# A change to a kernel

A Trainium2 kernel in Tile for eight cores. Each change is traced through the code before it is run; then its result is given, and at the end why.

## The inputs

From the reference program:

~~~python
kernel_name = 'mk_adj_resnorm_d4_adj_r2_b1cbf4'
~~~

The reference program's inputs, by name, type and shape, before any split over the cores:

~~~text
x: bfloat16 [8, 1024, 128]
adj: bfloat16 [1024, 1024]
L0_gnn_W: bfloat16 [128, 128]
L0_gnn_b_lin: bfloat16 [128]
L0_gnn_b: bfloat16 [128]
L1_gnn_W1: bfloat16 [256, 128]
L1_gnn_b1: bfloat16 [256]
L1_gnn_g1: bfloat16 [256]
L1_gnn_be1: bfloat16 [256]
L1_gnn_W2: bfloat16 [128, 256]
L1_gnn_b2: bfloat16 [128]
L1_gnn_g2: bfloat16 [128]
L1_gnn_be2: bfloat16 [128]
L2_gnn_W: bfloat16 [3, 128, 128]
L2_gnn_bias: bfloat16 [128]
L3_gnn_W: bfloat16 [128, 128]
L3_gnn_a: bfloat16 [256, 1]
~~~

## The kernel

This version passes the check below.

~~~python
from contextlib import ExitStack
from concourse import bass, mybir
from concourse.libnrt import PhysicalAddress, logical_to_physical_core_id
from concourse.replica_groups import get_dma_mask_from_physical
F32 = mybir.dt.float32
BF16 = mybir.dt.bfloat16
ACT = mybir.ActivationFunctionType
ALU = mybir.AluOpType
AX = mybir.AxisListType
N_CORES = 8
GROUPS = [list(range(N_CORES))]
NB = 8
S_BOUND = 40.0
def input_shard_spec():
    return {"x": (("core_a", "core_b", "hbm"), None, None)}
def _row(ap):
    return ap.rearrange("(o p) -> o p", o=1)
def kernel(tc, ins, outs):
    nc = tc.nc
    out = outs[0]
    V, S, T, G = nc.vector, nc.scalar, nc.tensor, nc.gpsimd
    with ExitStack() as es:
        sb = es.enter_context(tc.sbuf_pool(name="sb", bufs=1))
        wk = es.enter_context(tc.sbuf_pool(name="wk", bufs=3))
        ps = es.enter_context(tc.tile_pool(name="ps", bufs=1, space=bass.MemoryType.PSUM))
        def rsq(dst, var):
            S.activation(dst, var, ACT.Ln, bias=epsc[:])
            S.activation(dst, dst, ACT.Exp, scale=-0.5)
        def sbt(name, shape, dt=BF16):
            return sb.tile(shape, dt, name=name)
        def bank(name, b, shape, dt=F32):
            return ps.tile(shape, dt, name=name, offset=b * 2048)
        adjT = sbt("adjT", [128, NB, NB, 128])
        drec = sbt("drec", [128, NB, 129], F32)
        rec1 = sbt("rec1", [128, NB, 2, 3], F32)
        rec2 = sbt("rec2", [128, NB, 1, 3], F32)
        es.enter_context(tc.manual_schedule())
        S.preload_act_table_set("natural_log_exp_and_others")
        cc_scope = tc.collective(replica_groups=GROUPS, shared_outs=[adjT[:], drec[:], rec1[:], rec2[:]], sems=4)
        cc = cc_scope.__enter__()
        onesb = sbt("onesb", [128, 128])
        V.memset(onesb[:], 1.0)
        ident = sbt("ident", [128, 128])
        G.affine_select(out=ident[:], in_=onesb[:], compare_op=ALU.is_equal, fill=0.0, base=0, pattern=[[-1, 128]], channel_multiplier=1)
        epsc = sbt("epsc", [128, 1], F32)
        V.memset(epsc[:], 1e-5)
        nonesb = sbt("nonesb", [128, 128])
        V.memset(nonesb[:], -1.0)
        xs = sbt("xs", [128, NB, 128])
        nc.sync.dma_start(out=xs[:], in_=ins["x"][0].rearrange("(j p) c -> p j c", p=128))
        w0 = sbt("w0", [128, 128])
        nc.scalar.dma_start(out=w0[:], in_=ins["L0_gnn_W"][:, :])
        brow = sbt("brow", [1, 2, 128])
        blc = sbt("blc", [128, 1])
        nc.scalar.dma_start(out=blc[:], in_=ins["L0_gnn_b_lin"][:].rearrange("(p o) -> p o", o=1))
        adjn = sbt("adjn", [128, NB, 1024])
        adjo = sbt("adjo", [128, 1024])
        pid = nc.sync.partition_id()
        pid_g = G.partition_id()
        nc.sync.dma_start(out=adjn[:, 0, :], in_=ins["adj"][0:128, :])
        nc.sync.dma_start(out=adjo[:], in_=ins["adj"][bass.ds(pid * 128, 128), :])
        dgo = sbt("dgo", [128, 128])
        nc.sync.dma_start(out=dgo[:], in_=ins["adj"][bass.ds(pid * 128, 128), bass.ds(pid * 128, 128)])
        for q in range(1, 8):
            nc.sync.dma_start(out=adjn[:, q, :], in_=ins["adj"][q * 128:(q + 1) * 128, :])
        nc.scalar.dma_start(out=brow[:, 0, :], in_=_row(ins["L0_gnn_b_lin"][:]))
        nc.scalar.dma_start(out=brow[:, 1, :], in_=_row(ins["L0_gnn_b"][:]))
        b2col = sbt("b2col", [128, 1])
        nc.sync.dma_start(out=b2col[:], in_=ins["L2_gnn_bias"][:].rearrange("(p o) -> p o", o=1))
        w1n = sbt("w1n", [128, 2, 128])
        nc.sync.dma_start(out=w1n[:], in_=ins["L1_gnn_W1"][:, :].rearrange("(k p) d -> p k d", p=128))
        w2n = sbt("w2n", [128, 256])
        nc.sync.dma_start(out=w2n[:], in_=ins["L1_gnn_W2"][:, :])
        w3 = sbt("w3", [128, 128])
        nc.sync.dma_start(out=w3[:], in_=ins["L3_gnn_W"][:, :])
        a12 = sbt("a12", [128, 2])
        nc.sync.dma_start(out=a12[:], in_=ins["L3_gnn_a"][:, :].rearrange("(k p) o -> p (k o)", p=128))
        wl2 = sbt("wl2", [128, 3, 128])
        nc.sync.dma_start(out=wl2[:], in_=ins["L2_gnn_W"][:, :, :].rearrange("k f o -> f k o"))
        gcols = sbt("gcols", [128, 6])
        for nm, k, o in (("L1_gnn_g1", 2, 0), ("L1_gnn_be1", 2, 2), ("L1_gnn_g2", 1, 4), ("L1_gnn_be2", 1, 5)):
            nc.sync.dma_start(out=gcols[:, o:o + k], in_=ins[nm][:].rearrange("(k p) -> p k", p=128))
        cmat = sbt("cmat", [128, 128])
        G.tensor_scalar(cmat[:], ident[:], -1.0 / 128, None, ALU.add)
        identf = sbt("identf", [128, 128], F32)
        G.tensor_copy(identf[:], ident[:])
        onesf = sbt("onesf", [1, 128], F32)
        G.memset(onesf[:], 1.0)
        umask = sbt("umask", [128, 128])
        lmask = sbt("lmask", [128, 128])
        G.affine_select(out=umask[:], in_=onesb[:], compare_op=ALU.is_gt, fill=0.0, base=0, pattern=[[-1, 128]], channel_multiplier=1)
        G.affine_select(out=lmask[:], in_=onesb[:], compare_op=ALU.is_gt, fill=0.0, base=0, pattern=[[1, 128]], channel_multiplier=-1)
        selp = sbt("selp", [128, 2, 2, 128])
        for t in range(2):
            for h in range(2):
                G.affine_select(out=selp[:, t, h, :], in_=onesb[:], compare_op=ALU.is_equal, fill=0.0, base=128 * h - t, pattern=[[-2, 128]], channel_multiplier=1)
        st1 = sbt("st1", [128, 4, 6], F32)
        snd1 = sbt("snd1", [128, 2, 3], F32)
        snd2 = sbt("snd2", [128, 1, 3], F32)
        G.memset(snd1[:, :, 0:1], 1.0)
        G.memset(snd2[:, :, 0:1], 1.0)
        G.memset(st1[:, 3, 0:1], 512.0)
        warm = bank("warm", 7, [128, 4, 128])
        for i in range(8):
            T.matmul(warm[:], onesb[:], onesb[:].rearrange("p (a b) -> p a b", a=1).broadcast_to([128, 4, 128]), start=True, stop=True)
        xT = sbt("xT", [128, 1024])
        pt = bank("pt_x", 4, [128, NB, 128], BF16)
        for j in range(NB):
            T.transpose(pt[:, j, :], xs[:, j, :], ident[:])
        blf = sbt("blf", [128, 1], F32)
        V.tensor_copy(blf[:], blc[:])
        V.tensor_copy(xT[:], pt[:].rearrange("p j c -> p (j c)"))
        hT = sbt("hT", [128, 1024])
        ph = [bank("ph%d" % q, q, [128, 512]) for q in range(2)]
        for q in range(2):
            T.matmul(ph[q][:], w0[:], xT[:, q * 512:(q + 1) * 512], start=True, stop=True)
        S.activation(hT[:, 0:512], ph[0][:], ACT.Identity, bias=blf[:])
        V.tensor_scalar(hT[:, 512:1024], ph[1][:], blf[:], None, ALU.add)
        pa = bank("pa", 5, [128, NB, 128], BF16)
        for i in range(NB):
            T.transpose(pa[:, i, :], adjo[:, i * 128:(i + 1) * 128], ident[:])
        adjTo = sbt("adjTo", [128, NB, 128])
        S.copy(adjTo[:], pa[:])
        mb = sbt("mb", [128, NB, 1024])
        def make_mb(j, eng):
            eng.tensor_scalar(mb[:, j, :], adjn[:, j, :], 1e16, -1e16, ALU.mult, ALU.add)
        pS = {}
        def score(i):
            pS[i] = bank("pS", 2 * (i % 2), [128, 1024])
            for q in range(2):
                T.matmul(pS[i][:, q * 512:(q + 1) * 512], hT[:, i * 128:(i + 1) * 128], hT[:, q * 512:(q + 1) * 512], start=True, stop=True)
        score(0)
        score(1)
        hn = sbt("hn", [128, NB, 128])
        bsum = sbt("bsum", [1, 1, 128])
        ph2 = [bank("ph2%d" % q, 6 + q, [128, 4, 128]) for q in range(2)]
        def natural(q):
            T.matmul(ph2[q][:], onesb[0:1, :], bsum[:].broadcast_to([1, 4, 128]), start=True, stop=False)
            for j in range(4):
                T.matmul(ph2[q][:, j, :], xT[:, (4 * q + j) * 128:(4 * q + j + 1) * 128], w0[:], start=False, stop=(j == 3))
        dgm = sbt("dgm", [128, 128])
        drow = sbt("drow", [1, 128], F32)
        dsnd = sbt("dsnd", [128, 129], F32)
        dD = sbt("dD", [128, NB, 128])
        gf = sbt("gf", [128, 6], F32)
        dga = sbt("dga", [128, 2, 4, 128])
        dg = {}
        def deg_pool():
            own = bass.ds(pid_g * 128, 128)
            G.tensor_tensor(dga[:, 0], adjTo[:, 0:4, :], adjTo[:, 4:8, :], ALU.add)
            G.tensor_tensor(dga[:, 1], adjn[:, 0:4, own], adjn[:, 4:8, own], ALU.add)
            G.tensor_tensor(dga[:, 0], dga[:, 0], dga[:, 1], ALU.add)
        def deg_pe():
            prs = dg[0] = bank("prs", 7, [128, 128])
            T.matmul(prs[0:1, :], nonesb[:, 0:1], dgm[:], start=True, stop=False)
            for i in range(4):
                T.matmul(prs[0:1, :], onesb[:, 0:1], dga[:, 0, i, :], start=False, stop=(i == 3))
        def deg_act():
            S.activation(drow[:], dg[0][0:1, :], ACT.Ln, bias=1.0)
            S.activation(drow[:], drow[:], ACT.Exp, scale=-0.5)
        def dinv_pe():
            pbc = dg[1] = bank("pbc", 7, [128, 129])
            T.matmul(pbc[:, 0:128], onesf[:], drow[:], start=True, stop=True)
            T.matmul(pbc[:, 128:129], drow[:], onesf[:, 0:1], start=True, stop=True)
        def dinv_send():
            S.copy(dsnd[:], dg[1][:])
            cc.remote_dma_broadcast_einops(drec[:], dsnd[:], remote_sem=cc.sems[1], repeat="R p f -> S p R f")
            cc.wait_inc(cc.sems[0], 16, acquire=[adjT[:]])
            cc.wait_inc(cc.sems[1], 16, acquire=[drec[:]])
        dinvc = drec[:, :, 128]
        x1b = sbt("x1b", [128, NB, 128])
        x1s = sbt("x1s", [128, NB, 128])
        zall = sbt("zall", [128, NB, 128], F32)
        mv = sbt("mv0", [128, NB, 2], F32)
        rs0 = sbt("rs0", [128, NB], F32)
        rsd = sbt("rsd", [128, NB], F32)
        pA = [None, None]
        sm, nmx, pr, rsum, pT, pTs, pO = {}, {}, {}, {}, {}, {}, {}
        def smax(i):
            sm[i] = wk.tile([128, 1024], F32, name="sm")
            nmx[i] = wk.tile([128, 1], F32, name="nmx")
            V.tensor_tensor_reduce(out=sm[i][:], in0=pS[i][:], in1=mb[:, i, :], scale=-1.0, scalar=3e38, op0=ALU.add, op1=ALU.min, accum_out=nmx[i][:])
        def expo(i):
            pr[i] = wk.tile([128, 1024], BF16, name="pr")
            rsum[i] = wk.tile([128, 1], F32, name="rsum")
            S.activation(pr[i][:], sm[i][:], ACT.Exp, bias=nmx[i][:], scale=-1.0, accum_out=rsum[i][:])
        def trans(i):
            pT[i] = bank("pT", {1: 6, 3: 6, 5: 6, 7: 2}.get(i, 4), [128, NB, 128], BF16)
            for m in range(NB):
                T.transpose(pT[i][:, m, :], pr[i][:, m * 128:(m + 1) * 128], ident[:])
        def evac(i):
            pTs[i] = wk.tile([128, NB, 128], BF16, name="pTs")
            if i in (1, 3):
                S.copy(pTs[i][:], pT[i][:])
            else:
                V.tensor_copy(pTs[i][:], pT[i][:])
        def pv(i):
            pO[i] = bank("pO", {4: 7, 6: 0}.get(i, 5), [128, 128])
            for m in range(NB):
                T.matmul(pO[i][:], pTs[i][:, m, :], hn[:, m, :], start=(m == 0), stop=(m == NB - 1))
        rinv, stt = {}, {}
        def recip(i):
            rinv[i] = wk.tile([128, 1], F32, name="rinv")
            V.reciprocal(rinv[i][:], rsum[i][:])
        def resid(i):
            V.scalar_tensor_tensor(zall[:, i, :], pO[i][:], rinv[i][:], xs[:, i, :], ALU.mult, ALU.add)
        def stats(i):
            stt[i] = wk.tile([128, 6], F32, name="st")
            V.bn_stats(stt[i][:], zall[:, i, :])
        def aggr(i):
            V.bn_aggr(mv[:, i, :], stt[i][:])
        def norm(a, b):
            rsq(rs0[:, a:b], mv[:, a:b, 1])
        def scaled(a, b, eng):
            eng.tensor_tensor(rsd[:, a:b], rs0[:, a:b], dinvc[:, a:b], ALU.mult)
            for j in range(a, b):
                eng.tensor_scalar(x1s[:, j, :], zall[:, j, :], mv[:, j, 0:1], rsd[:, j:j + 1], ALU.subtract, ALU.mult)
        def plain(a, b, eng):
            for j in range(a, b):
                eng.tensor_scalar(x1b[:, j, :], zall[:, j, :], mv[:, j, 0:1], rs0[:, j:j + 1], ALU.subtract, ALU.mult)
        def agg(j, q):
            own = 4 * q <= j < 4 * q + 4
            if j == 0:
                pA[q] = bank("pA%d" % q, 6 + q, [128, 512])
            T.matmul(pA[q][:], x1s[:, j, :], adjT[:, 4 * q:4 * q + 4, j, :], start=(j == 0), stop=(j == NB - 1 and not own), skip_group_check=True)
            if own:
                T.matmul(pA[q][:, (j - 4 * q) * 128:(j - 4 * q + 1) * 128], x1s[:, j, :], ident[:], start=False, stop=(j == NB - 1), skip_group_check=True)
        make_mb(0, G)
        G.tensor_tensor(bsum[:], brow[:, 0:1, :], brow[:, 1:2, :], ALU.add)
        make_mb(1, G)
        G.tensor_tensor(dgm[:], dgo[:], ident[:], ALU.mult)
        cc.remote_dma_broadcast_einops(adjT[:].rearrange("p r m n -> p r (m n)"), adjTo[:].rearrange("p m n -> p (m n)"), remote_sem=cc.sems[0], repeat="R p f -> S p R f")
        for j in range(2, 8):
            make_mb(j, G)
        def keep_warm(b, n):
            w = bank("warm", b, [128, 4, 128])
            for i in range(n):
                T.matmul(w[:], onesb[:], onesb[:].rearrange("p (a b) -> p a b", a=1).broadcast_to([128, 4, 128]), start=True, stop=True)
        wT = sbt("wT", [128, NB, 128])
        w1T, w2T, w3T, wl2T = wT[:, 0:2, :], wT[:, 2:4, :], wT[:, 4, :], wT[:, 5:8, :]
        ng = sbt("ng", [128, 2], F32)
        smax(0)
        expo(0)
        smax(1)
        natural(0)
        score(2)
        natural(1)
        expo(1)
        for q in range(2):
            S.copy(hn[:, 4 * q:4 * q + 4, :], ph2[q][:])
        deg_pool()
        for t in range(7):
            if t + 3 < NB and t:
                score(t + 3)
            if t == 5:
                dinv_pe()
            trans(t)
            if t == 4:
                deg_pe()
            if t >= 1:
                pv(t - 1)
            if t == 0:
                score(3)
            if t >= 2:
                resid(t - 2)
            if t + 2 < NB and t < 5:
                smax(t + 2)
            if t:
                expo(t + 1)
            if t == 4:
                deg_act()
            evac(t)
            if t == 4:
                smax(7)
            if t >= 2:
                stats(t - 2)
            recip(t)
            if t >= 2:
                aggr(t - 2)
            if t == 5:
                dinv_send()
                norm(0, 2)
                scaled(0, 2, G)
            elif t == 6:
                norm(2, 4)
                scaled(2, 4, G)
                G.tensor_copy(gf[:], gcols[:])
                G.tensor_scalar(ng[:], gf[:, 0:2], -1.0, None, ALU.mult)
        trans(7)
        pv(6)
        resid(5)
        evac(7)
        stats(5)
        recip(7)
        resid(6)
        aggr(5)
        stats(6)
        norm(4, 6)
        pwt = [bank("pwt", 3, [128, 2, 128], BF16)]
        for k in range(2):
            T.transpose(pwt[0][:, k, :], w1n[:, k, :], ident[:])
        S.copy(wT[:, 0:2, :], pwt[0][:, 0:2, :])
        agg(0, 0)
        agg(0, 1)
        pv(7)
        resid(7)
        aggr(6)
        stats(7)
        V.tensor_tensor(rsd[:, 4:6], rs0[:, 4:6], dinvc[:, 4:6], ALU.mult)
        aggr(7)
        norm(6, 8)
        for j in (4, 5):
            V.tensor_scalar(x1s[:, j, :], zall[:, j, :], mv[:, j, 0:1], rsd[:, j:j + 1], ALU.subtract, ALU.mult)
        scaled(6, 8, V)
        for j, q in ((1, 0), (1, 1), (2, 0), (2, 1), (3, 0), (3, 1), (4, 0), (5, 0), (4, 1), (6, 0), (7, 0), (5, 1), (6, 1), (7, 1)):
            agg(j, q)
        plain(0, 8, G)
        ag = sbt("ag", [128, 1024])
        for q in range(2):
            V.tensor_tensor(ag[:, q * 512:(q + 1) * 512].rearrange("p (r n) -> p r n", r=4), pA[q][:].rearrange("p (r n) -> p r n", r=4), drec[:, 4 * q:4 * q + 4, 0:128], ALU.mult)
        pH = [[bank("pH%d%d" % (k, q), 2 * q + k, [128, 512]) for q in range(2)] for k in range(2)]
        for q in range(2):
            for k in (1, 0):
                T.matmul(pH[k][q][:], wT[:, k, :], ag[:, q * 512:(q + 1) * 512], start=True, stop=True)
        keep_warm(6, 4)
        junk = sbt("junk", [128, 512])
        asum = sbt("asum", [128, 3], F32)
        def act_stats(dst, src):
            S.activation(junk[:], src, ACT.Identity, accum_out=asum[:, 0:1])
            S.activation(junk[:], src, ACT.Square, accum_out=asum[:, 1:2])
            S.activation(dst[:, 1:2], asum[:, 0:1], ACT.Copy, scale=1.0 / 512)
            S.activation(asum[:, 2:3], asum[:, 0:1], ACT.Square, scale=512.0 ** -0.5)
            S.activation(dst[:, 2:3], asum[:, 2:3], ACT.Identity, bias=asum[:, 1:2], scale=-1.0)
        V.bn_stats(st1[:, 0, :], pH[0][0][:])
        V.bn_stats(st1[:, 2, :], pH[1][1][:])
        V.bn_stats(st1[:, 1, :], pH[0][1][:])
        act_stats(st1[:, 3, :], pH[1][0][:])
        V.bn_aggr(snd1[:, 1, 1:3], st1[:, 2:4, :].rearrange("p a b -> p (a b)")[:, 0:9])
        V.bn_aggr(snd1[:, 0, 1:3], st1[:, 0:2, :].rearrange("p a b -> p (a b)"))
        pwt2 = bank("pwt2", 4, [128, 6, 128], BF16)
        def bn_send(snd, rec, sem):
            cc.remote_dma_broadcast_einops(rec[:].rearrange("p r k t -> p r (k t)"), snd[:].rearrange("p k t -> p (k t)"), remote_sem=sem, repeat="R p f -> S p R f")
            cc.wait_inc(sem, 16, acquire=[rec[:]])
        wa1r = sbt("wa1r", [128, 128])
        wa2 = sbt("wa2", [128, 2])
        wcc = sbt("wcc", [128, 4, 128])
        wl2c, w3c = wcc[:, 0:3, :], wcc[:, 3, :]
        b2bc = sbt("b2bc", [128, 128])
        x2r = sbt("x2r", [128, NB, 128])
        bnd = sbt("bnd", [1, 1], F32)
        flag = sbt("flag", [1, 1], mybir.dt.int32)
        dU = sbt("dU", [128, NB, 128])
        dL = sbt("dL", [128, NB, 128])
        def fill1():
            for k, src in enumerate((w2n[:, 0:128], w2n[:, 128:256], w3[:], wl2[:, 0, :], wl2[:, 1, :], wl2[:, 2, :])):
                T.transpose(pwt2[:, k, :], src, ident[:])
            S.copy(wT[:, 2:8, :], pwt2[:])
        pcc = bank("pcc", 4, [128, 4, 128])
        pwa = bank("pwa", 5, [128, 258])
        def fill2_pe():
            T.matmul(pwa[:, 256:258], wT[:, 4, :], a12[:], start=True, stop=True)
            T.matmul(pwa[:, 0:128], wT[:, 4, :], a12[:, 0:1].broadcast_to([128, 128]), start=True, stop=True)
            T.matmul(pwa[:, 128:256], b2col[:].broadcast_to([128, 128]), cmat[:], start=True, stop=True)
            for k in range(4):
                T.matmul(pcc[:, k, :], wT[:, 5 + k if k < 3 else 4, :], cmat[:], start=True, stop=True)
        def fill2_act():
            S.copy(wa2[:], pwa[:, 256:258])
            S.copy(b2bc[:], pwa[:, 128:256])
            S.copy(wa1r[:], pwa[:, 0:128])
            S.copy(wcc[:], pcc[:])
        def fill3():
            p = bank("pwn", 5, [128, 2])
            for k in range(2):
                T.matmul(p[0:1, k:k + 1], wa2[:, k:k + 1], wa2[:, k:k + 1], start=True, stop=True)
            V.tensor_reduce(out=bnd[:], in_=p[0:1, :], axis=AX.X, op=ALU.max)
            V.tensor_scalar(flag[:], bnd[:], S_BOUND * S_BOUND / 130.0, None, ALU.is_gt)
        bn_send(snd1, rec1, cc.sems[2])
        for j in range(NB):
            G.tensor_tensor(dD[:, j, :], adjn[:, j, j * 128:(j + 1) * 128], ident[:], ALU.mult)
            G.tensor_tensor(dU[:, j, :], adjT[:, j, j, :], umask[:], ALU.mult)
            G.tensor_tensor(dL[:, j, :], adjT[:, j, j, :], lmask[:], ALU.mult)
        fill1()
        fill2_pe()
        keep_warm(6, 4)
        tot1 = sbt("tot1", [128, 2, 2], F32)
        nmg1 = sbt("nmg1", [128, 2], F32)
        rst1 = sbt("rst1", [128, 2], F32)
        sc1 = sbt("sc1", [128, 2], F32)
        sh1 = sbt("sh1", [128, 2], F32)
        for k in range(2):
            V.bn_aggr(tot1[:, k, :], rec1[:, :, k, :])
        rsq(rst1[:], tot1[:, :, 1])
        V.tensor_tensor(nmg1[:], tot1[:, :, 0], ng[:], ALU.mult)
        V.tensor_tensor(sc1[:], rst1[:], gf[:, 0:2], ALU.mult)
        for k in (1, 0):
            V.scalar_tensor_tensor(sh1[:, k:k + 1], rst1[:, k:k + 1], nmg1[:, k:k + 1], gf[:, 2 + k:3 + k], ALU.mult, ALU.add)
        keep_warm(6, 3)
        hr = sbt("hr", [128, 2, 1024])
        for q in range(2):
            sl = slice(q * 512, (q + 1) * 512)
            S.activation(hr[:, 0, sl], pH[0][q][:], ACT.Relu, bias=sh1[:, 0:1], scale=sc1[:, 0:1])
            hr1 = wk.tile([128, 512], BF16, name="hr1")
            V.tensor_scalar(hr1[:], pH[1][q][:], sc1[:, 1:2], sh1[:, 1:2], ALU.mult, ALU.add)
            V.tensor_scalar(hr[:, 1, sl], hr1[:], 0.0, None, ALU.max)
        pOT = [bank("pOT%d" % q, 6 + q, [128, 512]) for q in range(2)]
        for q in range(2):
            for k in range(2):
                T.matmul(pOT[q][:], wT[:, 2 + k, :], hr[:, k, q * 512:(q + 1) * 512], start=(k == 0), stop=(k == 1))
        fill2_act()
        keep_warm(2, 4)
        V.bn_stats(st1[:, 0, :], pOT[0][:])
        V.bn_stats(st1[:, 1, :], pOT[1][:])
        V.bn_aggr(snd2[:, 0, 1:3], st1[:, 0:2, :].rearrange("p a b -> p (a b)"))
        bn_send(snd2, rec2, cc.sems[3])
        zT = sbt("zT", [128, 1024])
        nlm = sbt("nlm", [128, 1], F32)
        pZ = [bank("pZ%d" % e, e, [128, 2, 128]) for e in range(4)]
        for e in range(4):
            T.matmul(pZ[e][:], ident[:], x1b[:, 2 * e:2 * e + 2, :], start=True, stop=False)
        V.tensor_scalar(nlm[:], snd2[:, 0, 1:2], -1.0, None, ALU.mult)
        V.tensor_scalar(zT[:, 512:1024], pOT[1][:], snd2[:, 0, 1:2], None, ALU.subtract)
        S.activation(zT[:, 0:512], pOT[0][:], ACT.Identity, bias=nlm[:])
        fill3()
        keep_warm(4, 4)
        unsafe = [nc.values_load(flag[0:1, 0:1], engines=[mybir.EngineType.PE, mybir.EngineType.Activation, mybir.EngineType.DVE], min_val=0, max_val=1)]
        tot2 = sbt("tot2", [128, 2], F32)
        nmg2 = sbt("nmg2", [128, 1], F32)
        rst2 = sbt("rst2", [128, 1], F32)
        sh2 = sbt("sh2", [128, 1])
        csc = sbt("csc", [128, 128])
        V.bn_aggr(tot2[:], rec2[:, :, 0, :])
        rsq(rst2[:], tot2[:, 1:2])
        V.scalar_tensor_tensor(nmg2[:], snd2[:, 0, 1:2], tot2[:, 0:1], gf[:, 4:5], ALU.subtract, ALU.mult)
        V.tensor_scalar(csc[:], cmat[:], rst2[:], gf[:, 4:5], ALU.mult, ALU.mult)
        V.scalar_tensor_tensor(sh2[:], rst2[:], nmg2[:], gf[:, 5:6], ALU.mult, ALU.add)
        x2b = sbt("x2b", [128, NB, 128])
        def ln_half(name, q, pz, dst, mid=lambda: None):
            mvv = sbt("mv%s%d" % (name, q), [128, 4, 2], F32)
            st = sbt("st%s%d" % (name, q), [128, 2, 6], F32)
            rsv = sbt("rs%s%d" % (name, q), [128, 4], F32)
            for j in range(2):
                V.bn_stats(st[:, j, :], pz[2 * q][:, j, :])
                S.activation(junk[:, 0:128], pz[2 * q + 1][:, j, :], ACT.Square, scale=128.0 ** -0.5, accum_out=mvv[:, 2 + j, 1:2])
            for j in range(2):
                V.bn_aggr(mvv[:, j, :], st[:, j, :])
            mid()
            rsq(rsv[:], mvv[:, :, 1])
            for j in range(2):
                S.activation(dst[:, 4 * q + 2 + j, :], pz[2 * q + 1][:, j, :], ACT.Copy, scale=rsv[:, 2 + j:3 + j])
            def apply():
                for j in range(2):
                    V.tensor_scalar(dst[:, 4 * q + j, :], pz[2 * q][:, j, :], rsv[:, j:j + 1], None, ALU.mult)
            return apply
        for e in range(4):
            for j in range(2):
                T.matmul(pZ[e][:, j, :], zT[:, (2 * e + j) * 128:(2 * e + j + 1) * 128], csc[:], start=False, stop=False)
            T.matmul(pZ[e][:], sh2[:].broadcast_to([128, 128]), cmat[:].rearrange("p (a d) -> p a d", a=1).broadcast_to([128, 2, 128]), start=False, stop=True)
        keep_warm(4, 4)
        ap0 = ln_half("a", 0, pZ, x2b)
        ap1 = ln_half("a", 1, pZ, x2b)
        ap0()
        ap1()
        for j in range(NB):
            G.tensor_tensor(x2r[:, j, :], x2b[:, j, :], b2bc[:], ALU.add)
        g = [sbt("g%d" % k, [128, 1024]) for k in range(3)]
        seq = [(0, 0), (2, 0), (1, 0), (1, 1), (0, 1), (2, 1)]
        gb = {(0, 0): 4, (2, 0): 5, (1, 0): 6, (1, 1): 7, (0, 1): 2, (2, 1): 3}
        gT = [t[:].rearrange("d (c p t) -> d c t p", c=4, t=2) for t in g]
        pZ2 = [bank("pZ2%d" % e, (0, 1, 4, 5)[e], [128, 2, 128]) for e in range(4)]
        x3b = sbt("x3b", [128, NB, 128])
        def l2_g(n_):
            k, q = seq[n_]
            b0 = 4 * q
            pg = bank("pg%d%d" % (k, q), gb[(k, q)], [128, 512])
            if k == 0:
                ops = []
            elif k == 1:
                ops = [(m, b0, min(m, b0 + 4), adjT[:, b0:min(m, b0 + 4), m, :]) for m in range(NB) if min(m, b0 + 4) > b0]
            else:
                ops = [(m, max(m + 1, b0), b0 + 4, adjT[:, max(m + 1, b0):b0 + 4, m, :]) for m in range(NB) if max(m + 1, b0) < b0 + 4]
            dg = (dD, dU, dL)[k]
            ops += [(m, m, m + 1, dg[:, m, :]) for m in range(b0, b0 + 4)]
            ops.sort(key=lambda o: o[0])
            for t, (m, lo, hi, rhs) in enumerate(ops):
                T.matmul(pg[:, (lo - b0) * 128:(hi - b0) * 128], x2b[:, m, :], rhs, start=(t == 0), stop=(t == len(ops) - 1), skip_group_check=True)
            sl = slice(q * 512, (q + 1) * 512)
            if n_ % 2:
                S.copy(g[k][:, sl], pg[:])
            else:
                V.tensor_copy(g[k][:, sl], pg[:])
        def l2_z(q, mid):
            for j in range(4):
                c, t = (4 * q + j) // 2, j % 2
                for h in range(2):
                    T.matmul(pZ2[c][:, t, :], selp[:, t, h, :], x2r[:, 2 * c + h, :], start=(t == 0 and h == 0), stop=False, skip_group_check=True)
            mid()
            for k in (0, 2, 1):
                for j in range(4):
                    c, t = (4 * q + j) // 2, j % 2
                    T.matmul(pZ2[c][:, t, :], gT[k][:, c, t, :], wl2c[:, k, :], start=False, stop=(t == 1 and k == 1), skip_group_check=True)
        for n_ in range(5):
            l2_g(n_)
        l2_z(0, lambda: None)
        ap0 = ln_half("b", 0, pZ2, x3b)
        l2_g(5)
        ap0()
        x3T = sbt("x3T", [128, 1024])
        x3v = x3T[:].rearrange("p (c a t) -> p c t a", c=4, t=2)
        psc = [bank("psc%d" % q, 6 + q, [128, 4, 2]) for q in range(2)]
        ps1 = [bank("ps1%d" % q, q, [128, 512]) for q in range(2)]
        pw = [bank("pw%d" % q, 2 + q, [128, 4, 128]) for q in range(2)]
        rho = sbt("rho", [128, 1024])
        rr = sbt("rr", [128, NB], F32)
        f2 = sbt("f2", [128, NB], F32)
        whe = sbt("whe", [128, NB, 129])
        def l3_tr(q):
            b0 = 4 * q
            pt3 = bank("pt3%d" % q, 2 + q, [128, 2, 2, 128], BF16)
            for j in range(4):
                T.transpose(pt3[:, j // 2, j % 2, :], x3b[:, b0 + j, :], ident[:])
            (S.copy if q else V.tensor_copy)(x3v[:, 2 * q:2 * q + 2], pt3[:])
        def l3_pe(q):
            b0 = 4 * q
            for j in range(4):
                T.matmul(psc[q][:, j, :], x3T[:, (b0 + j) * 128:(b0 + j + 1) * 128], wa2[:], start=True, stop=True)
            T.matmul(ps1[q][:], wa1r[:], x3T[:, q * 512:(q + 1) * 512], start=True, stop=True)
            for j in range(4):
                T.matmul(pw[q][:, j, :], x3T[:, (b0 + j) * 128:(b0 + j + 1) * 128], w3c[:], start=True, stop=True)
        def l3_in(q):
            b0 = 4 * q
            l3_pe(q)
            S.activation(rr[:, b0:b0 + 4], psc[q][:, :, 1], ACT.Exp, scale=0.8)
            S.activation(rho[:, q * 512:(q + 1) * 512], ps1[q][:], ACT.Exp, scale=-0.8)
        def l3_f2(q):
            b0 = 4 * q
            S.activation(f2[:, b0:b0 + 4], psc[q][:, :, 1], ACT.Exp, scale=0.2)
            S.activation(whe[:, b0:b0 + 4, 128:129], psc[q][:, :, 1:2], ACT.Exp, scale=0.2)
        def l3_whe(lo, hi):
            for j in range(lo, hi):
                S.activation(whe[:, j, 0:128], pw[j // 4][:, j % 4, :], ACT.Copy, scale=f2[:, j:j + 1])
        t3 = sbt("t3", [128, 2, NB, 512])
        def l3_max(eng, h, lo, hi):
            for m in range(lo, hi):
                eng.tensor_scalar(t3[:, h, m, :], rho[:, h * 512:(h + 1) * 512], rr[:, m:m + 1], None, ALU.max)
        p3 = sbt("p3", [128, 4, NB, 256])
        def l3_mask(eng, c, lo, hi):
            eng.tensor_tensor(p3[:, c, lo:hi].rearrange("p m (r n) -> p m r n", r=2), t3[:, c // 2, lo:hi, (c % 2) * 256:(c % 2) * 256 + 256].rearrange("p m (r n) -> p m r n", r=2), adjT[:, 2 * c:2 * c + 2, lo:hi].rearrange("p r m n -> p m r n"), ALU.mult)
        l2_z(1, lambda: l3_tr(0))
        ap1 = ln_half("b", 1, pZ2, x3b, lambda: l3_in(0))
        l3_max(V, 0, 0, 3)
        ap1()
        l3_f2(0)
        l3_max(V, 0, 3, 4)
        for c in (0, 1):
            l3_mask(G, c, 0, 2)
            l3_mask(V, c, 2, 4)
        l3_whe(0, 2)
        for j in (2, 3):
            V.tensor_scalar(whe[:, j, 0:128], pw[0][:, j, :], f2[:, j:j + 1], None, ALU.mult)
        keep_warm(7, 2)
        l3_tr(1)
        l3_in(1)
        keep_warm(4, 4)
        l3_max(V, 0, 4, 8)
        for c in (0, 1):
            l3_mask(V, c, 4, 8)
        l3_f2(1)
        l3_whe(4, 8)
        cc_scope.__exit__(None, None, None)
        every = adjn[:].rearrange("p (c r) (s n) -> p c (r s) n", c=4, s=4)
        c2 = es.enter_context(tc.collective(replica_groups=GROUPS, shared_outs=[adjn[:]], sems=4))
        z3 = sbt("z3", [128, NB, 128], F32)
        vv3 = sbt("vv3", [128, NB, 2], F32)
        st3 = sbt("st3", [128, 6], F32)
        rs3 = sbt("rs3", [128, NB], F32)
        pO3 = {}
        with tc.If(unsafe[0] > 0):
            for i in range(NB):
                pe = bank("pe", 4, [128, 1024])
                for q in range(2):
                    sl = slice(q * 512, (q + 1) * 512)
                    T.matmul(pe[:, sl], wa2[:, 1:2].broadcast_to([128, 128]), x3T[:, sl], start=True, stop=False)
                    T.matmul(pe[:, sl], x3T[:, i * 128:(i + 1) * 128], wa2[:, 0:1].broadcast_to([128, 512]), start=False, stop=True)
                lr = wk.tile([128, 1024], F32, name="sm")
                V.tensor_copy(lr[:], pe[:])
                V.scalar_tensor_tensor(lr[:], lr[:], 0.2, lr[:], ALU.mult, ALU.max)
                fmx = wk.tile([128, 1], F32, name="nmx")
                fsm = wk.tile([128, 1024], F32, name="sm")
                V.tensor_tensor_reduce(out=fsm[:], in0=lr[:], in1=mb[:, i, :], scale=-1.0, scalar=3e38, op0=ALU.add, op1=ALU.min, accum_out=fmx[:])
                fpr = wk.tile([128, 1024], BF16, name="pr")
                S.activation(fpr[:], fsm[:], ACT.Exp, bias=fmx[:], scale=-1.0)
                pf = bank("pf", 6, [128, NB, 128], BF16)
                for m in range(NB):
                    T.transpose(pf[:, m, :], fpr[:, m * 128:(m + 1) * 128], ident[:])
                V.tensor_copy(adjT[:, i], pf[:])
            V.memset(rho[:], 1.0)
            V.memset(rr[:], 0.0)
            for q in range(2):
                V.tensor_copy(whe[:, 4 * q:4 * q + 4, 0:128], pw[q][:])
            V.memset(whe[:, :, 128:129], 1.0)
            for r in range(4):
                V.tensor_copy(p3[:, r // 2, :, (r % 2) * 128:(r % 2) * 128 + 128], adjT[:, r])
        def l3_pv(c):
            p3v = p3[:, c].rearrange("p m (a t) -> p m t a", t=2)
            for t in range(2):
                j = 2 * c + t
                pO3[j] = bank("pO3_%d" % j, (0, 1, 6, 7, 4, 5, 2, 3)[j], [128, 129])
                for i, m in enumerate(range(NB)):
                    T.matmul(pO3[j][:], p3v[:, m, t, :], whe[:, m, :], start=(i == 0), stop=(i == NB - 1))
        def l3_resid(c):
            js = (2 * c, 2 * c + 1)
            rin = {}
            for j in js:
                rin[j] = wk.tile([128, 1], F32, name="rin%d" % (j % 2))
                V.reciprocal(rin[j][:], pO3[j][:, 128:129])
            for j in js:
                V.scalar_tensor_tensor(z3[:, j, :], pO3[j][:, 0:128], rin[j][:], x3b[:, j, :], ALU.mult, ALU.add)
        def l3_norm(c, dve):
            js = slice(2 * c, 2 * c + 2)
            for j in (2 * c, 2 * c + 1):
                if dve and j % 2 == 0:
                    V.bn_stats(st3[:], z3[:, j, :])
                    V.bn_aggr(vv3[:, j, :], st3[:])
                else:
                    S.activation(junk[:, 0:128], z3[:, j, :], ACT.Square, scale=128.0 ** -0.5, accum_out=vv3[:, j, 1:2])
            rsq(rs3[:, js], vv3[:, js, 1])
            for t in range(2):
                j = 2 * c + t
                if dve and t == 0:
                    V.tensor_scalar(every[:, c, 0, t * 128:t * 128 + 128], z3[:, j, :], rs3[:, j:j + 1], None, ALU.mult)
                else:
                    S.activation(every[:, c, 0, t * 128:t * 128 + 128], z3[:, j, :], ACT.Copy, scale=rs3[:, j:j + 1])
        l3_pv(0)
        l3_pv(1)
        l3_max(V, 1, 0, 5)
        l3_mask(G, 2, 0, 2)
        l3_mask(G, 3, 0, 2)
        l3_resid(0)
        l3_norm(0, False)
        l3_max(V, 1, 5, NB)
        l3_mask(V, 2, 2, 8)
        l3_pv(2)
        l3_resid(1)
        l3_norm(1, False)
        l3_mask(V, 3, 2, 8)
        l3_pv(3)
        l3_resid(2)
        l3_norm(2, True)
        l3_resid(3)
        l3_norm(3, True)
        for arm in tc.SwitchCoreId([mybir.EngineType.Pool]):
            node, rank = arm.node_id_4, arm.logical % N_CORES
            phys = [logical_to_physical_core_id(arm.logical - rank + r, node) for r in range(N_CORES)]
            dst = PhysicalAddress.from_phys(phys[0], node_id=node)
            masks = [get_dma_mask_from_physical(p, phys[0]) for p in phys]
            if rank == 0:
                c2.wait_entry_barrier(synchronizes=[])
            for c in range(4):
                if rank:
                    c2.remote_dma(every[:, c, rank, :], every[:, c, 0, :], remote_sem=c2.sems[c], pid=dst.pnc, routing_id=dst.rid, dma_engine_mask=masks[rank])
            if rank == 0:
                for c in range(4):
                    c2.wait_inc(c2.sems[c], sum(m.bit_count() for m in masks[1:]), acquire=[every[:, c]])
        with tc.If(pid == 0):
            for c in range(4):
                nc.sync.dma_start(out=out[:, c * 256:(c + 1) * 256, :].rearrange("r (p t) d -> p r (t d)", t=2), in_=every[:, c])
~~~

## The check

Each version is built for the chip and then run in the instruction-level simulator with its race detector on. The run must end, and the outputs must be finite and agree with the reference within bounds. A version can fail by a data race, a semaphore race, a deadlock, NaN or inf, wrong values, a read of memory that it has not written, or a refusal by the build. The simulator fills memory that was never written with NaN and refuses most reads of bytes that still belong to an earlier tile. Tile gives a tile its slot at its first write; tiles of one tag take their slots in the order in which the code first writes them, while other ready work may be reordered; a deadlock over slots is found when the kernel is built.

## Change 1, to the kernel above

~~~diff
--- before.py
+++ after.py
@@ -562,8 +562,9 @@
         l3_in(1)
         keep_warm(4, 4)
         l3_max(V, 0, 4, 8)
-        for c in (0, 1):
-            l3_mask(V, c, 4, 8)
+        l3_mask(G, 1, 4, 6)
+        l3_mask(V, 0, 4, 8)
+        l3_mask(V, 1, 6, 8)
         l3_f2(1)
         l3_whe(4, 8)
         cc_scope.__exit__(None, None, None)
@@ -571,7 +572,6 @@
         c2 = es.enter_context(tc.collective(replica_groups=GROUPS, shared_outs=[adjn[:]], sems=4))
         z3 = sbt("z3", [128, NB, 128], F32)
         vv3 = sbt("vv3", [128, NB, 2], F32)
-        st3 = sbt("st3", [128, 6], F32)
         rs3 = sbt("rs3", [128, NB], F32)
         pO3 = {}
         with tc.If(unsafe[0] > 0):
@@ -600,13 +600,20 @@
             V.memset(whe[:, :, 128:129], 1.0)
             for r in range(4):
                 V.tensor_copy(p3[:, r // 2, :, (r % 2) * 128:(r % 2) * 128 + 128], adjT[:, r])
+        nrr = sbt("nrr", [128, NB], F32)
+        whr = sbt("whr", [128, 4, 129])
         def l3_pv(c):
             p3v = p3[:, c].rearrange("p m (a t) -> p m t a", t=2)
             for t in range(2):
                 j = 2 * c + t
                 pO3[j] = bank("pO3_%d" % j, (0, 1, 6, 7, 4, 5, 2, 3)[j], [128, 129])
-                for i, m in enumerate(range(NB)):
-                    T.matmul(pO3[j][:], p3v[:, m, t, :], whe[:, m, :], start=(i == 0), stop=(i == NB - 1))
+                if c >= 2:
+                    for m in range(4, NB):
+                        T.matmul(pO3[j][:], adjT[:, 2 * c:2 * c + 2, m, :].rearrange("p r (a t) -> p t r a", t=2)[:, t], whr[:, m - 4, :], start=(m == 4), stop=False)
+            for t in range(2):
+                j = 2 * c + t
+                for m in range(NB):
+                    T.matmul(pO3[j][:], p3v[:, m, t, :], whe[:, m, :], start=(c < 2 and m == 0), stop=(m == NB - 1))
         def l3_resid(c):
             js = (2 * c, 2 * c + 1)
             rin = {}
@@ -618,12 +625,14 @@
         def l3_norm(c, dve):
             js = slice(2 * c, 2 * c + 2)
             for j in (2 * c, 2 * c + 1):
-                if dve and j % 2 == 0:
+                if dve:
+                    st3 = wk.tile([128, 6], F32, name="st3")
                     V.bn_stats(st3[:], z3[:, j, :])
                     V.bn_aggr(vv3[:, j, :], st3[:])
                 else:
                     S.activation(junk[:, 0:128], z3[:, j, :], ACT.Square, scale=128.0 ** -0.5, accum_out=vv3[:, j, 1:2])
             rsq(rs3[:, js], vv3[:, js, 1])
+        def l3_out(c, dve):
             for t in range(2):
                 j = 2 * c + t
                 if dve and t == 0:
@@ -632,22 +641,31 @@
                     S.activation(every[:, c, 0, t * 128:t * 128 + 128], z3[:, j, :], ACT.Copy, scale=rs3[:, j:j + 1])
         l3_pv(0)
         l3_pv(1)
-        l3_max(V, 1, 0, 5)
-        l3_mask(G, 2, 0, 2)
-        l3_mask(G, 3, 0, 2)
+        S.activation(nrr[:], rr[:], ACT.Copy, scale=-1.0)
+        for m in range(4, NB):
+            S.activation(t3[:, 1, m, :], rho[:, 512:1024], ACT.Relu, bias=nrr[:, m:m + 1])
+        for m in range(4, NB):
+            S.activation(whr[:, m - 4, :], whe[:, m, :], ACT.Copy, scale=rr[:, m:m + 1])
+        l3_max(V, 1, 0, 4)
+        for c in (2, 3):
+            l3_mask(G, c, 0, 2)
+            l3_mask(V, c, 2, 4)
         l3_resid(0)
         l3_norm(0, False)
-        l3_max(V, 1, 5, NB)
-        l3_mask(V, 2, 2, 8)
-        l3_pv(2)
+        l3_out(0, False)
+        l3_mask(V, 2, 4, 8)
         l3_resid(1)
         l3_norm(1, False)
-        l3_mask(V, 3, 2, 8)
+        l3_out(1, False)
+        l3_pv(2)
+        l3_mask(V, 3, 4, 8)
         l3_pv(3)
         l3_resid(2)
         l3_norm(2, True)
         l3_resid(3)
         l3_norm(3, True)
+        l3_out(2, True)
+        l3_out(3, True)
         for arm in tc.SwitchCoreId([mybir.EngineType.Pool]):
             node, rank = arm.node_id_4, arm.logical % N_CORES
             phys = [logical_to_physical_core_id(arm.logical - rank + r, node) for r in range(N_CORES)]
~~~

### Trace

1. The diff in order.
 - Before the first collective closes: the mask of `p3[:, 1, 4:8]` is split, with Pool taking m 4-5 and Vector m 6-7; `p3[:, 0, 4:8]` stays on Vector.
 - The `sb` tile `st3` is removed.
 - New `sb` tiles `nrr` [128,8] F32 and `whr` [128,4,129] BF16 appear after the `If`.
 - `l3_pv`: for c≥2, four matmuls per t with `adjT` stationary and `whr` moving come first, then eight with `p3`; banks 4, 5, 2, 3.
 - `l3_norm`: `st3` becomes a `wk` tile (three slots), and both j of a dve call use bn_stats. The output half becomes `l3_out`.
 - Tail: `t3[:, 1, 4:8]` is written by Scalar as Relu; `whr` is written by Scalar; masks, `l3_pv` and `l3_out` are reordered. No semaphore or collective line changes.

2. Pool mask. `l3_mask(G, 1, 4, 6)` reads `t3[:, 0, 4:6, 256:512]` and `adjT[:, 2:4, 4:6]`, and writes `p3[:, 1, 4:6]`. Its producer is `l3_max(V, 0, 4, 8)`, one line above. Vector's `l3_mask(V, 1, 6, 8)` writes m 6-7, so c=1 is filled as 0-1 Pool, 2-3 Vector, 4-5 Pool, 6-7 Vector. Everything is in SBUF, which Pool may use. The consumer `l3_pv(1)` is on TensorE, and the branch also overwrites `p3[:, 1]` on Vector. Could the branch overtake the Pool write? These are plain tile accesses whose WAW and RAW edges Tile tracks and turns into semaphores, so both wait.

3. Is the split of the maximum right? Formerly weight p = max(rho, rr)·adj for every m. Now for m 4-7 `t3` holds `ACT.Relu` of rho + `nrr`, with `nrr` = -rr, so relu(rho-rr). Since max(rho, rr) = relu(rho-rr) + rr, the missing part is the sum over m of adj·rr·whe. `whr[:, m - 4, :]` is `whe[:, m, :]` scaled by `rr[:, m:m + 1]`, all 129 columns, so the denominator column 128 is corrected too. m=4 gives slot 0 and m=7 slot 3; the shape [128,4,129] is exactly filled. For m 0-3, `l3_max(V, 1, 0, 4)` keeps the old form and no correction is added.

4. Are c=0 and c=1 left consistent? They use `t3[:, 0]`, still made by max for m 0-7, and `c >= 2` skips the correction. The two h halves are separate, so they do not mix.

5. Column order of the new stationary operand. `adjT[:, 2 * c:2 * c + 2, m, :]` is [128,2,128]; split as `(a t)` with t=2 and indexed by t it is [128,2,64], column r·64+a taken from n = 2a+t. On the `p3` side the 256 columns are r·128+n, rearranged as `(a t)` with a up to 127: column a' = r·64+n//2, same t. For r=1, n=5: t=1, a=2, column 66 on both sides. The two sums meet in matching rows of `pO3`.

6. Is that operand legal? It has partitions on dim 0 and two free dims, steps 1024 and 2 elements, 128 columns, bf16. The Trainium skill (SBUF) gives operands as step/count pairs on a 4-D layout, with partitions only in dim 0; both steps fit 16 bits and stay within adjT's 8192-element row. The fast weight load in the Trainium skill's TensorE page describes a single column step and does not say how two free dims are handled. Moving operands with two dims are already used against a flat output in `agg`. No printed rule forbids this form on the stationary side; it remains the least certain point.

7. Accumulation flags. For c=2: bank 4 receives start at m=4, then m=5..7; bank 5 likewise; then eight more into bank 4, stop at m=7, and eight into bank 5. Can the second start clear the first group? A `first_mm` clears only the bank it writes, and 4≠5. For c=3 the banks are 2 and 3. For c<2, `start=(c < 2 and m == 0)` starts once in the second loop, and `bank(...)` is called in the first. Each sum is cleared once.

8. Banks 2-5 before reuse. Bank 4/5 held `warm`, `pe` and `pZ2`; banks 2/3 held `pw`, whose readers are the `whe` writes and the branch's copy. The first write of `pO3_4` is now the `adjT` matmul, earlier relative to the masks, but Tile orders it after the release of the old tile, whose accessors all stand earlier in the code. The last reader of `pw[1]`, `l3_whe(4, 8)` or the branch, precedes `l3_pv(3)`.

9. The branch `unsafe > 0`. It sets rho=1, rr=0, and adjT to the softmax weights. Then `nrr`=0, Relu(1)=1, so `p3[:, 2:4]` becomes adjT for m 4-7, and `whr`=0 adds nothing; m 0-3 gives max(1,0)=1. Both paths read rr after the branch, because `nrr` is computed below the `If`.

10. Who writes before each read? `whe[:, 4:8, 128]` comes from `l3_f2(1)` and 0:128 from `l3_whe(4, 8)`. `t3[:, 1, 4:8]` is written by Scalar before `l3_mask(V, 2, 4, 8)` and `l3_mask(V, 3, 4, 8)`. `p3[:, 2]`: m 0-1 Pool, 2-3 Vector, 4-7 Vector, all ahead of `l3_pv(2)`; `p3[:, 3]` likewise before `l3_pv(3)`. No NaN gap appears.

11. Activation legality. Relu with a [128,1] F32 bias and Copy with a [128,1] scale both appear earlier under the same preloaded set, and the Trainium skill (ScalarE) lists relu and copy as in every set. The `t3` and `whr` outputs are bf16 SBUF, with no accumulator.

12. `st3` slots. Four tiles are drawn: norm(2) two, norm(3) two, over three slots. The fourth write waits for the first tile's `bn_aggr`, earlier on the same Vector stream, so no slot cycle arises. Using variance instead of mean square for odd j agrees if z3 has zero row mean: `w3c` and `csc` come through `cmat`, which removes the mean, and the even j already relied on that.

13. Engine cycles and order of outputs. In code order each consumer follows its producer: pv(0), pv(1), the Scalar block, resid(0), norm(0), out(0), through out(3). `l3_out(2, True)` and `l3_out(3, True)` precede the `remote_dma` of `every`. No forward wait exists.

14. Space. `whr` adds 1032 bytes and `nrr` 32; the new `wk` slots nearly replace the removed tile. The large tiles sum to about 183 KiB against roughly 208 usable, so the growth is small.

15. Weighing. No fault follows from the lines. The riskiest access is the strided two-dim `adjT` stationary read; its index order closes with `p3[:, c].rearrange("p m (a t) -> p m t a", t=2)`, and its values are ordered after the branch by Tile. The forecast is a pass, with residual doubt on a build rule for that operand.

Verdict before the run: it passes the check (chance of passing: 85 in 100).

### Result

The version was refused by the build.

~~~text
AssertionError: matmul: the stationary operand (lhsT) lowers to [[8192, 128], [1024, 2], [2, 64]], which must be a [K, M] pattern with exactly one free dimension (got 3 dims including the partition dim); slice or rearrange lhsT so its free dims merge (the compiler back end: "RHS AP can only have one free dimension")
~~~

## Trying a fix

The message wants one free dimension on the stationary operand. Its pattern is the change's `adjT[:, 2 * c:2 * c + 2, m, :]` slice indexed by t: row 8192 on 128 partitions, then r with step 1024 and count 2, then a with step 2 and count 64. Merging needs the r step to equal 64·2 = 128, but r jumps 8·128 = 1024. The `p3v` operands merge, because there r and n are adjacent in 256 columns. A repair can supply the weights for m 4-7 in that layout, read after the branch. A packed Pool copy does so and keeps the 128-column order r·64+a and the accumulation groups; separate matmuls per r would start halves of a bank. The other stationary operands, `gT` and `x1s` included, have one free dimension.

~~~diff
--- before.py
+++ after.py
@@ -603,4 +603,5 @@
         nrr = sbt("nrr", [128, NB], F32)
         whr = sbt("whr", [128, 4, 129])
+        adp = sbt("adp", [128, 2, 4, 256])
         def l3_pv(c):
             p3v = p3[:, c].rearrange("p m (a t) -> p m t a", t=2)
@@ -610,5 +611,5 @@
                 if c >= 2:
                     for m in range(4, NB):
-                        T.matmul(pO3[j][:], adjT[:, 2 * c:2 * c + 2, m, :].rearrange("p r (a t) -> p t r a", t=2)[:, t], whr[:, m - 4, :], start=(m == 4), stop=False)
+                        T.matmul(pO3[j][:], adp[:, c - 2].rearrange("p m (a t) -> p m t a", t=2)[:, m - 4, t, :], whr[:, m - 4, :], start=(m == 4), stop=False)
             for t in range(2):
                 j = 2 * c + t
@@ -649,4 +650,5 @@
         l3_max(V, 1, 0, 4)
         for c in (2, 3):
+            G.tensor_copy(adp[:, c - 2].rearrange("p m (r n) -> p m r n", r=2), adjT[:, 2 * c:2 * c + 2, 4:8].rearrange("p r m n -> p m r n"))
             l3_mask(G, c, 0, 2)
             l3_mask(V, c, 2, 4)
~~~

The stationary read becomes 64 pairs' even or odd columns of 256 adjacent ones: step 2, count 128, one free dimension. The copy uses the access shapes of `l3_mask`, stands below the `If` and above `l3_pv(2)`, and writes every element read. `adp` adds 2·4·256·2 = 4096 bytes to roughly 185 KiB, below about 208. Remaining doubt lies in faults that the refusal hid, such as the new accumulation order or numeric bounds; a pass is likely. Chance of passing: 88 in 100.

The patched version passed the check.

The pass confirms that `adp` gives a stationary operand that the build accepts, with results within bounds; the patched version was not run on a chip. It cures the fault and gives up the direct read of `adjT`: the `whr` matmuls of each c now also wait for a Pool copy, and `adp` takes 4096 bytes per partition. Vector could copy instead, below the `If`. The forecast's "64 pairs'" is false: 256 columns are 128 pairs.

## Why change 1 failed

The deciding rule comes from the message: the stationary operand `lhsT` must be [K, M] with exactly one free dimension. Before the change, `l3_pv` took its stationary operand only from `p3`, whose columns have a single step, and `adjT` reached matmuls only as a moving operand, for which several free dims are accepted.

On a chip. The build refuses this version, so no program exists and nothing reaches a chip.

The trace in hindsight. Step 6 went wrong. It wrote the right shape, "two free dims, steps 1024 and 2 elements, 128 columns", then passed it on the general step/count layout of SBUF operands and on the moving operands in `agg`. A moving operand is no precedent for a stationary one. "No printed rule forbids this form" closed the step on the absence of a rule. The printed code hinted otherwise: before the change, its matmuls take patterns whose free dims do not merge only as moving operands. A hint is not a rule, so the exact limit had to be known.

Step 15 named this operand as riskiest and kept a doubt about a build rule for it. Yet what it offered for the pass was the index order and the ordering after the branch, which concern values and not legality. Step 14 is loose on a point that decides nothing: the `wk` tag `st3` takes three slots where the removed tile took one. Steps 5 and 7 hold: the patched version keeps r·64 + a as the output row, and its start and stop flags are unchanged.

To carry over. When a tile slice becomes the stationary operand of a matmul, write its step/count pairs and check that all free dims merge into one (outer step = inner step × inner count); a multi-dim moving operand elsewhere proves nothing about it.
